# A change to a kernel

A Trainium2 kernel in Tile. Each change is traced through the code before it is run; then its result is given, and at the end why.

## The inputs

From the reference program:

~~~python
kernel_name = 'mk_flamingo_gated_d4_seqx_r4_766c80'
~~~

The reference program's inputs, by name, type and shape:

~~~text
x: float32 [4, 512, 512]
ctx_1024: float32 [4, 512, 256]
fside_BxSx2_0: float32 [4, 512, 2]
g_xattn: float32 [4]
g_ffn: float32 [4]
L0_xattn_Wq: float32 [512, 512]
L0_xattn_bq: float32 [512]
L0_xattn_Wk: float32 [256, 512]
L0_xattn_bk: float32 [512]
L0_xattn_Wv: float32 [256, 512]
L0_xattn_bv: float32 [512]
L0_xattn_Wkv_dca: float32 [256, 1024]
L0_xattn_bkv_dca: float32 [1024]
L0_xattn_qn_w: float32 [32]
L0_xattn_qn_b: float32 [32]
L0_xattn_kn_w: float32 [32]
L0_xattn_kn_b: float32 [32]
L0_xattn_kn_dca_w: float32 [32]
L0_xattn_kn_dca_b: float32 [32]
L0_xattn_Wo: float32 [512, 512]
L0_xattn_bo: float32 [512]
L0_ffn_up_weight: float32 [2048, 512]
L0_ffn_down_weight: float32 [512, 2048]
L0_ffn_up_scale: float32 [2048]
L0_ffn_down_scale: float32 [512]
L0_ffn_output_scale: float32 [1]
L1_xattn_Wq: float32 [128, 256]
L1_xattn_bq: float32 [128]
L1_xattn_Wk: float32 [128, 256]
L1_xattn_bk: float32 [128]
L1_ffn_weight: int8 [512, 512]
L1_ffn_w_scale: float32 [512, 1]
L1_ffn_bias: float32 [512]
L2_xattn_in_proj_w: float32 [512, 256]
L2_xattn_conv_w: float32 [512, 4]
L2_xattn_conv_b: float32 [512]
L2_xattn_x_proj_w: float32 [48, 512]
L2_xattn_dt_proj_w: float32 [512, 16]
L2_xattn_dt_proj_b: float32 [512]
L2_xattn_A_log: float32 [512, 16]
L2_xattn_D: float32 [512]
L2_ffn_gate_w: float32 [8, 512]
L2_ffn_w_gate: float32 [8, 512, 352]
L2_ffn_w_up: float32 [8, 512, 352]
L2_ffn_w_down: float32 [8, 352, 512]
L3_xattn_Wq: float32 [512, 512]
L3_xattn_Wkv: float32 [256, 1024]
L3_xattn_Wout: float32 [512, 512]
L3_xattn_bout: float32 [512]
L3_ffn_Wsh_up: float32 [2, 512, 256]
L3_ffn_Wsh_down: float32 [2, 256, 512]
L3_ffn_Wrt_up: float32 [16, 512, 256]
L3_ffn_Wrt_down: float32 [16, 256, 512]
L3_ffn_W_router: float32 [512, 16]
~~~

## The kernel

This version passes the check below. Parts that the changes do not touch are left out, as marked.

~~~python
import math
from contextlib import ExitStack, contextmanager
import concourse.bass as bass
import concourse.tile as tile
from concourse import mybir
from concourse.masks import make_identity
from concourse._compat import with_exitstack
F32 = mybir.dt.float32
BF16 = mybir.dt.bfloat16
F16 = mybir.dt.float16
I8 = mybir.dt.int8
I32 = mybir.dt.int32
# ... lines 13 to 15 left out
AX = mybir.AxisListType
P = 128
NB = 4
S = 512
D = 512
DC = D // P
TB = S // P
NT = NB * TB
CTX = 256
CC = CTX // P
class Behind:
    def __init__(self):
        self.waiting = []
    def __call__(self, f, *args, more=False):
        if not more:
            self.end()
        self.waiting.append((f, args))
    def end(self):
        for f, args in self.waiting:
            f(*args)
        self.waiting = []
class Net:
    def __init__(self, ctx, tc, a):
        self.nc, self.tc, self.a = tc.nc, tc, a
        self.last = None
        nc = self.nc
        self.const = ctx.enter_context(tc.tile_pool(name="const", bufs=1))
# ... lines 43 to 55 left out
        self.ident = self.const.tile([P, P], F32, name="ident")
# ... lines 57 to 92 left out
    def pools(self, **bufs):
        with ExitStack() as stack:
            for name, n in bufs.items():
                space = {"space": bass.MemoryType.PSUM} if name[0:2] == "ps" else {}
                p = self.tc.tile_pool(name=name, bufs=n, reuse_waits="tile", **space)
                setattr(self, name, stack.enter_context(p))
            yield
# ... lines 100 to 105 left out
    def w(self, name):
        return self.wp.tile([P, 2048], F32, tag="w", name=name)
    def u(self, name):
        return self.up.tile([P, 2048], F32, tag="u", name=name)
    def t(self, name):
        return self.tp.tile([P, 512], F32, tag="t", name=name)
    def s(self, name, n, key=None, dtype=F32):
        return self.sp.tile([P, n], dtype, tag=key or name, name=name)
    def mm(self, name):
        return self.ps1.tile([P, 512], F32, tag="mm", name=name)
    def sc(self, name):
        return self.ps2.tile([P, 2, 512], F32, tag="sc", name=name)
# ... lines 118 to 126 left out
    def lnstats(self, name, tiles, key="", root=True):
# ... lines 128 to 145 left out
        for _ in range(4):
# ... lines 147 to 151 left out
    def ln(self, name, tiles, out=None):
# ... lines 153 to 155 left out
        for i, x in enumerate(tiles):
            xl = out[:, i, :] if out is not None else self.t(f"xl_{name}_{i}")
# ... lines 158 to 162 left out
    def lnT(self, name, b, rows=None, room=None):
        nc = self.nc
        xl = self.ln(name, self.x[b * TB : (b + 1) * TB])
# ... lines 166 to 169 left out
        xT = (room or self.u)(f"xT_{name}").rearrange("p (c n) -> p c n", c=DC)
        for c in range(DC):
            pt = self.mm(f"pt_{name}_{c}")
# ... lines 173 to 178 left out
    def transposed(self, name, src, dst, i=0, tied=False):
        pt = self.mm(f"ptr_{name}")
        for c in range(4):
            ins = self.nc.tensor.transpose(
# ... lines 183 to 187 left out
    def chain(self, out, pairs, tied=False):
        for i, (l, r) in enumerate(pairs):
            ins = self.nc.tensor.matmul(
# ... lines 191 to 201 left out
        self.last = ins
    def together(self, products, after=()):
        tc = self.tc
        for i, (out, l, r, flags) in enumerate(products):
            with ExitStack() as stack:
                if i:
                    stack.enter_context(tc.high_priority())
                ins = self.nc.tensor.matmul(out, lhsT=l, rhs=r, **flags).ins
            self.tie(ins)
            for other in after if i == 0 else ():
                tc.add_manual_dep(
                    ins, other.name,
                    mybir.DependencyInfo(mybir.DependencyClass.Sync, mybir.DependencyReason.DATA),
                    reason="start together",
                )
    def s0(self):
# ... lines 218 to 283 left out
        def pieces(b):
# ... lines 285 to 288 left out
            kT, qT = (self.kq.tile([P, 4, S], F32, tag=k, name=f"s0_{k}_{b}") for k in ("kT", "qT"))
# ... lines 290 to 296 left out
            def kv(k):
# ... lines 298 to 308 left out
                dst = room["k"][:, k * 512 : (k + 1) * 512]
# ... lines 310 to 314 left out
            def turned(k, y, dst, wi):
                pt = self.sc(f"s0_pt{k}_{b}_{y}").rearrange("p i (g n) -> p i g n", g=4)
# ... lines 317 to 326 left out
            def xT(y):
                if y == 0:
                    mv, rs = stats[b]
                    room["xl"] = []
                    for i, x in enumerate(xs):
                        xl = self.t(f"s0_xl_{b}_{i}")
# ... lines 333 to 337 left out
                pt = self.sc(f"s0_ptx_{b}_{y}")
# ... lines 339 to 346 left out
            def query(y):
                if y == 0:
                    small("q")
                pq = self.sc(f"s0_pq_{b}_{y}")
# ... lines 351 to 370 left out
            def short():
# ... lines 372 to 374 left out
                ps = self.sc(f"s0_ld_{b}").rearrange("p i (t n) -> p (i t) n", n=256)
# ... lines 376 to 394 left out
            def shortT():
                pt = self.sc(f"s0_ptw_{b}")
# ... lines 397 to 410 left out
        def second():
# ... lines 412 to 429 left out
            pt = self.sc("s0_ptd")[:, 0, 0 : 4 * n].rearrange("p (g b k) -> p b g k", g=4, b=NB)
# ... lines 431 to 471 left out
        def maxima():
            freed = []
            def turn(b, g, nmx):
# ... lines 475 to 480 left out
                pt = self.ps2.tile([P, TB * P], BF16, tag="sc", name=f"s0_ptm_{b}_{g}")
# ... lines 482 to 489 left out
            waiting = None
            for b in range(NB):
                kT, qT = made[b][0:2]
                for g in range(4):
                    nmx = self.s(f"s0_nmx_{b}_{g}", 16, "s0_nmx")
                    for t in range(TB):
                        for y in range(2):
                            if waiting and t == 1:
                                turn(*waiting)
                                waiting = None
                            ps = self.sc(f"ps_s0_{b}_{g}_{t}_{y}")
                            parts = []
# ... lines 502 to 509 left out
                            def after(ps=ps, nmx=nmx, at=4 * t + 2 * y):
                                with self.tc.high_priority():
                                    i = nc.vector.tensor_reduce(
                                        nmx[:, at : at + 2], ps[:, :, 0:M],
                                        axis=AX.X, op=ALU.max, negate=True,
# ... lines 515 to 517 left out
                    waiting = b, g, nmx
            turn(*waiting)
        behind, later = Behind(), Behind()
        av, sm, oTs = {}, {}, {}
        def weigh(b, g, k, prs):
# ... lines 523 to 528 left out
            def part(out, lhs):
                parts = []
# ... lines 531 to 548 left out
        def summed(b, g, r):
# ... lines 550 to 558 left out
            if g == 3:
                for y in range(2):
                    behind(project, b, y, more=True)
        def project(b, y):
            po = self.sc(f"s0_po_{b}_{y}")
# ... lines 564 to 571 left out
        def flush(what):
            last, what.waiting = what.waiting, []
            for f, args in last:
                f(*args)
# ... lines 576 to 581 left out
        for _ in range(LEAD):
            parts, freed, after = next(beside)
            self.together(parts, freed)
            after()
        for b in range(NB):
            kT, qT = made[b][0:2]
            todo = pieces(b + 1) if b + 1 < NB else []
            room, count = 32 - LEAD, len(todo)
            slot = 0
            for g in range(4):
                for k in range(TB):
                    n = min(P, M - k * P)
                    prs = [None, None]
                    for i in (1, 0):
                        pl = self.ps4.tile([P, 2, S], F32, tag="pl", name=f"pl_s0_{b}_{g}_{k}_{i}")
                        parts, less = [], []
                        for j in (2 * i, 2 * i + 1):
                            rows = slice(32 * j, 32 * (j + 1))
                            out = pl[0:n, j % 2, :]
                            parts.append((
                                out, kT[rows, g, k * P : k * P + n], qT[rows, g, :],
                                dict(start=True, stop=False),
                            ))
                            less.append((
# ... lines 606 to 608 left out
                        more, freed, after = next(beside, None) or ([], [], None)
                        self.together(parts + more, freed)
                        self.together(less)
                        prs[i] = self.up.tile(
                            [P, 2, S], F32, tag="pr", name=f"pr_s0_{b}_{g}_{k}_{i}", bufs=4
                        )
                        nc.scalar.activation(prs[i][0:n], pl[0:n], AF.Exp)
                        if after:
                            after()
                        flush((later, behind)[i])
                        if i == 1:
                            behind(weigh, b, g, k, prs, more=True)
                        slot += 1
                        while todo and (count - len(todo)) * room < slot * count:
                            todo.pop(0)()
            assert not todo
        while behind.waiting:
            flush(behind)
            flush(later)
# ... lines 628 to 631 left out
    def s1(self, states, aside):
# ... lines 633 to 635 left out
        for c in range(DC):
# ... lines 637 to 639 left out
            wu.append(t)
        wd = []
        for c in range(4):
# ... lines 643 to 648 left out
            wd.append(v)
# ... lines 650 to 655 left out
        behind = Behind()
# ... lines 657 to 659 left out
        HT = TB // 2
        def down(i, f2, hT):
            if f2 == 0:
                accs[i] = [self.mm(f"s1_acc_{i}_{t}") for t in range(HT)]
            for j in range(2):
                f = 2 * f2 + j
                for t in range(HT):
                    ins = nc.tensor.matmul(
# ... lines 668 to 672 left out
                    ).ins
                    self.tie(ins)
# ... lines 675 to 679 left out
        for i in range(2 * NB):
            b, cols = i // 2, slice(i % 2 * HT * P, (i % 2 + 1) * HT * P)
            for f2 in range(FC // 2):
# ... lines 683 to 685 left out
                for j in range(2):
                    fs = slice((2 * f2 + j) * P, (2 * f2 + j + 1) * P)
                    self.chain(
                        ph[:, j, :], [(wu[c][:, fs], xTs[b][:, c, cols]) for c in range(DC)],
# ... lines 690 to 692 left out
                behind.end()
# ... lines 694 to 699 left out
                behind(down, i, f2, hT, more=True)
                aside(1)
        behind.end()
    def s2(self, aside):
# ... lines 704 to 708 left out
        for b in range(NB):
            qk = []
            cx = self.context("s2", b)
            for i in range(2):
                pq = self.mm(f"s2_pq_{b}_{i}")
                self.chain(
                    pq,
# ... lines 716 to 721 left out
                nc.vector.tensor_scalar(t, pq, bqk[:, i : i + 1], None, op0=ALU.add)
                qk.append(t)
            aT = self.w(f"s2_aT_{b}").rearrange("p (k n) -> p k n", k=TB)
            for m in range(TB):
# ... lines 726 to 731 left out
                nc.vector.tensor_reduce(nmx, pe, axis=AX.X, op=ALU.max, negate=True)
                at = self.t(f"s2_at_{b}_{m}")
                nc.scalar.activation(at, pe, AF.Exp, bias=nmx, accum_out=sm)
# ... lines 735 to 737 left out
            xT = self.lnT(f"s2_{b}", b, room=self.w)
            aside(2)
            for t in range(TB):
                po = self.mm(f"s2_po_{b}_{t}")
                self.chain(
                    po, [(xT[:, k, t * P : (t + 1) * P], aT[:, k, :]) for k in range(TB)]
                )
                self.residual(b * TB + t, po, self.gx[:, 1:2])
    def s3(self, aside):
        nc, a = self.nc, self.a
        MAGIC = 1.5 * 2.0**23
        w8 = self.wp.tile([P, DC, 128], I32, tag="w", name="s3_w8")
        nc.sync.dma_start(w8, a["s3_wT"].rearrange("(c p) n -> p c n", p=P))
        w = self.wp.tile([P, DC, 512], BF16, tag="w", name="s3_w")
# ... lines 752 to 754 left out
        for b in range(NB):
            xl = self.ln(f"s3_{b}", self.x[b * TB : (b + 1) * TB])
            aside(1)
            isc = self.s(f"s3_isc_{b}", TB, "s3_isc")
            for t in range(TB):
                nc.vector.tensor_reduce(
                    isc[:, t : t + 1], xl[t], axis=AX.X, op=ALU.max, apply_absolute_value=True
# ... lines 762 to 765 left out
            for t in range(TB):
                q = xl[t]
# ... lines 768 to 771 left out
                qb = self.tp.tile([P, 512], BF16, tag="t", name=f"s3_q_{b}_{t}")
                nc.vector.tensor_scalar(qb, q, 127.0, None, op0=ALU.min)
                pt = self.ps1.tile([P, 512], BF16, tag="mm", name=f"s3_pt_{b}_{t}")
                for c in range(DC):
                    cs = slice(c * P, (c + 1) * P)
                    nc.tensor.transpose(pt[:, cs], qb[:, cs], self.ident16)
                qT = self.tp.tile([P, 512], BF16, tag="t", name=f"s3_qT_{b}_{t}")
                self.evict(t, qT, pt)
                po = self.mm(f"s3_po_{b}_{t}")
                self.chain(po, [(qT[:, c * P : (c + 1) * P], w[:, c, :]) for c in range(DC)])
# ... lines 782 to 785 left out
                h = self.tp.tile([P, 512], F16, tag="t", name=f"s3_h_{b}_{t}")
                nc.vector.tensor_tensor(h, r, bias, op=ALU.add)
                self.residual(b * TB + t, h, self.gf[:, 1:2])
    def states(self):
# ... lines 790 to 809 left out
        nc.scalar.activation(am, am, AF.Exp)
        nc.vector.tensor_scalar(am, am, -1.0, None, op0=ALU.mult)
        names = (("dl", 512), ("du", 512), ("u", 512), ("bc", 2 * N), ("y", 512))
        rows = [
            {k: self.dp.tile([n, S], F32, name=f"s4_{k}_{b}") for k, n in names} for b in range(NB)
        ]
        self.out4 = [r["y"] for r in rows]
        pre = lambda name: self.psb.tile([P, S], F32, tag="pre", name=f"s4_{name}")
        def pieces(b):
            part = lambda k, e: rows[b][k][e * P : (e + 1) * P, :]
            room = {}
            def channels(e):
                if e == 0:
                    room["cx"] = self.context("s4", b)
                    room["u"] = self.up.tile([P, EC, S], F32, tag="u4", name=f"s4_u_{b}", bufs=1)
# ... lines 825 to 830 left out
                xp = self.tp.tile([P, S + 3], F32, tag="t", name=f"s4_xp_{b}_{e}")
                nc.gpsimd.memset(xp[:, 0:3], 0.0)
                nc.scalar.copy(xp[:, 3 : S + 3], pi)
                xc = self.t(f"s4_xc_{b}_{e}")
                nc.vector.tensor_scalar(xc, xp[:, 0:S], cw[:, e, 0:1], None, op0=ALU.mult)
                for k in range(1, 4):
                    nc.vector.scalar_tensor_tensor(
                        xc, xp[:, k : S + k], cw[:, e, k : k + 1], xc, op0=ALU.mult, op1=ALU.add
# ... lines 839 to 842 left out
            def low():
# ... lines 844 to 846 left out
                nc.scalar.copy(room["low"][0 : 3 * N], pd)
# ... lines 848 to 855 left out
            def delta(es):
                raw(es[1])
                vs, zs = ([room.pop((k, e)) for e in es] for k in ("v", "z"))
                z1s = [self.t(f"s4_z1_{b}_{e}") for e in es]
                for z, z1 in zip(zs, z1s):
                    nc.scalar.activation(z, z, AF.Exp, scale=-1.0)
# ... lines 862 to 876 left out
        def state(b, e, n, dl, du):
            br, cr, da, h = (
                self.qp.tile([P, S], F32, tag=k, name=f"s4_{k}_{b}_{e}_{n}", bufs=bufs)
                for k, bufs in (("B", 4), ("C", 5), ("da", 2), ("h", 7))
            )
            db = self.psb.tile([P, S], F32, tag="db", name=f"s4_db_{b}_{e}_{n}")
# ... lines 883 to 885 left out
            nc.scalar.activation(da, dl, AF.Exp, scale=am[:, e, n : n + 1])
# ... lines 887 to 889 left out
        def summed(n, hs, y):
            parts = []
            for i, h in enumerate(hs):
                for r in range(2):
                    at = r if i == 0 else 1 - r
                    k = slice(64 * r, 64 * (r + 1))
                    parts.append((
                        y[64 * at : 64 * (at + 1), i, :], self.ident[k, k], h[k, :],
                        dict(start=(n == 0), stop=(n == N - 2)),
                    ))
            self.together(parts)
# ... lines 901 to 904 left out
        def row(k, b, e):
            t = self.qp.tile(
                [P, S], F32, tag=f"r{k}", name=f"s4_r{k}_{b}_{e}", bufs=1 + (k != "u")
# ... lines 908 to 910 left out
        def channels_done(b, e, u, y):
            r, r0 = self.t(f"s4_yr_{b}_{e}"), self.t(f"s4_y0_{b}_{e}")
            nc.scalar.copy(r[0:64], y[64:128, 1, :])
            nc.scalar.copy(r[64:128], y[0:64, 1, :])
            nc.scalar.copy(r0, y[:, 0, :])
# ... lines 916 to 922 left out
        waiting, done, rest = None, None, None
        for b in range(NB):
            todo = pieces(b + 1) if b + 1 < NB else []
            for e in range(EC):
                dl, du = (row(k, b, e) for k in ("dl", "du"))
                y = self.psb.tile([P, 2, S], F32, tag="y", name=f"s4_y_{b}_{e}")
                for n in range(0, N, 2):
                    if waiting:
                        summed(*waiting)
                    hs = [state(b, e, n + i, dl, du) for i in range(2)]
                    waiting = (n, hs, y)
# ... lines 934 to 943 left out
                    if todo and n % 6 == 2:
                        todo.pop(0)()
                    yield
        summed(*waiting)
        channels_done(*done)()
    def s4(self, aside):
        nc = self.nc
        EC = DC
        for b in range(NB):
# ... lines 953 to 961 left out
            for t in range(TB):
                pt = self.mm(f"s4_pt_{b}_{t}")
                for e in range(EC):
                    nc.tensor.transpose(
                        pt[:, e * P : (e + 1) * P], g[:, e, t * P : (t + 1) * P], self.ident
                    )
                self.residual(b * TB + t, pt, self.gx[:, 2:3])
    def top2(self, name, wr, E, keep=None):
        nc = self.nc
        pr = self.mm(f"{name}_pr")
        for b in range(NB):
            xT = self.lnT(f"{name}_{b}", b, rows=self.sorted[name][1])
            if keep is not None:
                keep.append(xT)
            for t in range(b * TB, (b + 1) * TB):
                self.chain(
                    pr[:, t * E : (t + 1) * E],
                    [
                        (xT[:, c, (t % TB) * P : (t % TB + 1) * P], wr[:, c, :])
# ... lines 981 to 989 left out
        big = lambda k: self.sp.tile([P, NT * E], F32, tag=f"top_{k}", name=f"{name}_{k}", bufs=1)
        row = lambda k: self.sp.tile([P, NT], F32, tag=f"row_{k}", name=f"{name}_{k}", bufs=1)
        p, q = three(big("p")), three(big("q"))
        m = row("m")
        nc.vector.tensor_reduce(m, three(pr[:, 0 : NT * E]), axis=AX.X, op=ALU.max, negate=True)
        nc.vector.tensor_tensor(p, three(pr[:, 0 : NT * E]), wide(m), op=ALU.add)
        nc.scalar.activation(p, p, AF.Exp)
        nc.vector.tensor_reduce(m, p, axis=AX.X, op=ALU.add)
# ... lines 998 to 1000 left out
        for i in range(2):
            top = self.const.tile([P, NT], F32, name=f"{name}_top{i}")
            nc.vector.tensor_reduce(top, p, axis=AX.X, op=ALU.max)
            nc.vector.tensor_tensor(q, p, wide(top), op=ALU.is_equal)
            nc.vector.tensor_tensor(q, q, down, op=ALU.mult)
            nc.vector.tensor_reduce(m, q, axis=AX.X, op=ALU.max)
# ... lines 1007 to 1010 left out
            hots.append(hot)
            tops.append(top)
# ... lines 1013 to 1018 left out
    def places(self, name, hots, E):
# ... lines 1020 to 1023 left out
        tmp = lambda k, n: self.sp.tile([P, n], F32, tag=f"pl_{k}", name=f"{name}_{k}", bufs=1)
        room = self.u(f"{name}_room")
        hot, keep, cnt, upto = (room[:, 256 * k : 256 * k + NT * E] for k in range(4))
        nc.vector.tensor_tensor(t3(hot), hots[0], hots[1], op=ALU.add)
        before = self.mm(f"{name}_before")[:, 0 : NT * E]
        inside = self.mm(f"{name}_inside")[:, 0 : NT * E]
        nc.tensor.matmul(before, lhsT=self.tri, rhs=hot, start=True, stop=True)
# ... lines 1031 to 1060 left out
        of = tmp("of", blocks)
        nc.vector.tensor_reduce(of, le, axis=AX.X, op=ALU.add)
        ofi = self.sp.tile([P, blocks], I32, tag="pl_ofi", name=f"{name}_ofi", bufs=1)
        nc.vector.tensor_scalar(ofi, of, float(E - 1), None, op0=ALU.min)
        nc.vector.tensor_tensor(nb, end, nb, op=ALU.subtract)
        nc.vector.tensor_scalar(nb, nb, float(P), None, op0=ALU.mult)
# ... lines 1067 to 1073 left out
        at, blk = tmp("at", 2 * NT), tmp("blk", 2 * NT)
        for i in range(2):
            nc.vector.tensor_tensor(hots[i], hots[i], t3(hot), op=ALU.mult)
            nc.vector.tensor_reduce(
                at[:, i * NT : (i + 1) * NT], hots[i], axis=AX.X, op=ALU.add
            )
        base = tmp("base", blocks)
        nc.vector.tensor_scalar(base, js, float(P), self.fill, op0=ALU.mult, op1=ALU.add)
# ... lines 1082 to 1088 left out
        for i in range(2):
            ts = slice(i * NT, (i + 1) * NT)
            one = self.op.tile([P, NT, P], BF16, tag="one", name=f"{name}_one{i}")
            what = self.op.tile([P, NT, 3, blocks], BF16, tag="what", name=f"{name}_what{i}")
# ... lines 1093 to 1098 left out
            nc.vector.tensor_tensor(
                what[:, :, 0, :],
# ... lines 1101 to 1104 left out
            nc.vector.tensor_scalar(
                what[:, :, 1, :], what[:, :, 0, :], self.pcol, None, op0=ALU.mult
            )
            nc.vector.tensor_tensor(
                what[:, :, 2, :],
                what[:, :, 0, :],
# ... lines 1111 to 1113 left out
            for t in range(NT):
                nc.tensor.matmul(
                    inv,
                    lhsT=one[:, t, :],
                    rhs=what[:, t].rearrange("p a j -> p (a j)"),
# ... lines 1119 to 1131 left out
        to, fr = (
            self.sp.tile([P, blocks], I32, tag=f"pl_{k}", name=f"{name}_{k}", bufs=1)
# ... lines 1134 to 1138 left out
    def fetch(self, name, j, fr):
        t = self.bp.tile([P, D], F32, tag="xb", name=f"{name}_xb_{j}", bufs=5)
        self.nc.gpsimd.indirect_dma_start(
# ... lines 1142 to 1144 left out
            in_offset=bass.IndirectOffsetOnAxis(ap=fr[:, j : j + 1].bitcast(U32), axis=0),
        )
        return t
    def blocks(self, name, places, up, down):
# ... lines 1149 to 1151 left out
        def turned(j):
# ... lines 1153 to 1155 left out
            xT = self.t(f"{name}_xbT_{j}").rearrange("p (c n) -> p c n", c=DC)
            self.transposed(f"{name}_xb_{j}", rows.pop(j), xT, 1, tied=True)
            return xT
        def put(j, po):
            y = self.bp.tile([P, D], F32, tag="yb", name=f"{name}_yb_{j}", bufs=3)
            self.evict(j, y, po)
            i = self.nc.gpsimd.indirect_dma_start(
                out=self.sorted[name][2],
                out_offset=bass.IndirectOffsetOnAxis(ap=to[:, j : j + 1].bitcast(U32), axis=0),
                in_=y,
                in_offset=None,
            )
            for other in done:
                self.tc.declare_no_dep(i.ins, other.ins, reason="rows of their own")
            done.append(i)
        xT, h = turned(0), None
        for j in range(n):
            got = up(j, xT)
            if j + 1 < n:
                xT = turned(j + 1)
            if h is not None:
                put(j - 1, down(j - 1, h))
            h = got
        put(n - 1, down(n - 1, h))
    def expert(self, ofi, j, E):
        return self.nc.sync.value_load(ofi[0:1, j : j + 1], min_val=0, max_val=E - 1)
    def combine(self, name, weights, tiles, out=None):
        ys = self.sorted[name][2][0 : 2 * NT * P, :].rearrange("(i t p) n -> t p i n", i=2, p=P)
        for t in tiles:
            y = self.bp.tile([P, 2, D], F32, tag="y2", name=f"{name}_y2_{t}", bufs=self.y2)
# ... lines 1186 to 1190 left out
    def s5(self):
        nc, a = self.nc, self.a
        E, I = 8, 352
        parts = [(0, P), (P, P), (2 * P, I - 2 * P)]
# ... lines 1195 to 1203 left out
        def up(j, xT):
# ... lines 1205 to 1219 left out
            pg = self.sc(f"pg_s5_{j}")
            for i, ww in enumerate((wg, wu)):
                for k, (lo, n) in enumerate(parts):
                    self.chain(
                        pg[0:n, i, k * P : (k + 1) * P],
                        [(ww[:, c, lo : lo + n], xT[:, c, :]) for c in range(DC)],
# ... lines 1226 to 1228 left out
            last = parts[2][1]
            for rows, cols in ((P, slice(0, 2 * P)), (last, slice(2 * P, 3 * P))):
                nc.scalar.activation(g[0:rows, cols], pg[0:rows, 0, cols], AF.Silu)
                nc.vector.tensor_tensor(
                    g[0:rows, cols], g[0:rows, cols], pg[0:rows, 1, cols], op=ALU.mult
                )
            return g, wd
        def down(j, got):
            g, wd = got
            po = self.mm(f"s5_po_{j}")
            self.chain(
                po, [(g[0:n, k * P : (k + 1) * P], wd[0:n, k, :]) for k, (_, n) in enumerate(parts)],
# ... lines 1241 to 1243 left out
        self.blocks("s5", places, up, down)
        self.wt5 = wt
    def rope(self, name, ps, t, out):
        nc = self.nc
        H = 32
        x = ps.rearrange("p (m h k) -> p m h k", m=2, h=H)
        cos, sin = (v[:, t, :].unsqueeze(1).to_broadcast([P, H, 8]) for v in self.trig)
        for i in range(2):
            tmp = self.t(f"rt_{name}_{i}")[:, 0 : H * 8].rearrange("p (h k) -> p h k", h=H)
            dst = out[:, :, 8 * i : 8 * i + 8]
            nc.vector.tensor_tensor(tmp, x[:, 1, :, :], (sin, cos)[i], op=ALU.mult)
            nc.vector.tensor_tensor(dst, x[:, 0, :, :], (cos, sin)[i], op=ALU.mult)
            nc.vector.tensor_tensor(dst, dst, tmp, op=(ALU.subtract, ALU.add)[i])
    def padded(self, name, n, fill):
        rooms = [
            self.rp.tile([P, 32, 32], F32, tag=f"r{i}", name=f"{name}_r{i}", bufs=1)
            for i in range(n)
        ]
        for r in rooms:
            self.nc.gpsimd.memset(r[:, :, 16:32], 0.0)
# ... lines 1264 to 1278 stand in the diff
        H, HD, VW = 32, 16, self.VW
        pos = self.const.tile([P, NT, 2], F32, name="s6_pos")
        nc.sync.dma_start(pos, a["pos"].rearrange("(t p) k -> p t k", p=P))
        fr = self.const.tile([P, 4], F32, name="s6_fr")
        for i in range(4):
            nc.gpsimd.memset(fr[:, i : i + 1], float(10000.0 ** (-i / 4)))
        self.trig = []
        TAU_HI = 6.28125
        TAU_LO = 2 * math.pi - TAU_HI
        MAGIC = 1.5 * 2.0**23
        for name, shift in (("cos", 0.25), ("sin", 0.0)):
            an = self.const.tile([P, NT * 8], F32, name=f"s6_{name}")
# ... lines 1291 to 1309 left out
            self.trig.append(an.rearrange("p (t k) -> p t k", k=8))
        wkv = self.kp.tile([P, CC, 1024], F32, tag="wkv", name="s6_wkv", bufs=1)
        nc.sync.dma_start(wkv, a["s6_wkv"].rearrange("(c p) n -> p c n", p=P))
        ropes = self.padded("s6_k", 2, 4.0)
        vs = []
        for i in range(2):
# ... lines 1316 to 1320 left out
            vs.append(v)
        self.k6 = [self.dp.tile([P, 8, S], F32, name=f"s6_kd_{b}") for b in range(NB)]
        self.v6 = [self.dp.tile([S, VW], F32, name=f"s6_vd_{b}") for b in range(NB)]
        last = None
        for b in range(NB):
            cx = self.context("s6", b)
            for k in range(TB):
                ks = slice(k * P, (k + 1) * P)
                pkv = self.sc(f"s6_pkv_{b}_{k}")
# ... lines 1330 to 1332 left out
                self.rope(f"k_{b}_{k}", pkv[:, 0, :], b * TB + k, ropes[k % 2])
                v = vs[k % 2]
                nc.scalar.copy(
                    v[:, 0 : H * 17].rearrange("p (h d) -> p h d", d=17)[:, :, 0:16],
                    pkv[:, 1, :].rearrange("p (h d) -> p h d", d=HD),
                )
                nc.sync.dma_start(self.v6[b][ks, :], v)
                if last:
                    self.keyT(*last)
                last = b, k, ropes[k % 2]
                yield
# ... lines 1344 to 1355 stand in the diff
        H, HD, VW = 32, 16, self.VW
        wq = self.w("s6_wq").rearrange("p (c n) -> p c n", c=DC)
        wo = self.w("s6_wo").rearrange("p (c n) -> p c n", c=DC)
        nc.sync.dma_start(wq, a["s6_wq"].rearrange("(c p) n -> p c n", p=P))
        bo = self.bcast("s6_bo", a["s6_bo"])
        ropes = self.padded("s6_q", 2, None)
        halves = lambda k, b: [
            self.kq.tile([P, 4, S], F32, tag=k, name=f"s6_{k}_{b}_{y}") for y in range(2)
# ... lines 1364 to 1369 stand in the diff
        ]
        for v in top:
            nc.gpsimd.memset(v, 0.0)
        def pieces(b):
            kT, qT = halves("kT", b), halves("qT", b)
            va = self.vp.tile([P, TB, VW], F32, tag="v", name=f"s6_v_{b}")
            made[b] = kT, qT, va
            for y in range(2):
                nc.sync.dma_start(kT[y], self.k6[b][:, 4 * y : 4 * y + 4, :])
            nc.sync.dma_start(va, self.v6[b].rearrange("(k p) n -> p k n", p=P))
            xs = self.x[b * TB : (b + 1) * TB]
            room = {}
            cols = lambda k: slice(k * P, (k + 1) * P)
            def xT(y):
                if y == 0:
                    mv, rs = stats[b]
                    room["xl"] = []
                    for i, x in enumerate(xs):
                        xl = self.t(f"s6_xl_{b}_{i}")
                        nc.vector.tensor_scalar(
                            xl, x, mv[:, i, 0:1], rs[:, i : i + 1], op0=ALU.subtract, op1=ALU.mult
# ... lines 1391 to 1408 stand in the diff
                self.combine("s5", self.wt5, range(b * TB, (b + 1) * TB))
                stats[b] = self.lnstats(
# ... lines 1411 to 1422 stand in the diff
                if t:
                    out.append(lambda t=t: queryT(t - 1))
            return out + [lambda: None, lambda: queryT(TB - 1)]
        def maxima():
            freed = []
            def turn(b, g):
                qT = made[b][1][g // 4]
                pt = self.mm(f"s6_ptm_{b}_{g}")
                for t in range(TB):
                    nc.tensor.transpose(
                        pt[:, t * P : (t + 1) * P],
                        top[g % 2][:, t].rearrange("p j k -> p (j k)"),
                        self.ident,
                    )
                nc.vector.tensor_tensor(qT[:, g % 4, :], qT[:, g % 4, :], pt, op=ALU.add)
            waiting = None
            for b in range(NB):
                kT, qT = made[b][0:2]
                for g in range(8):
                    for t in range(TB):
                        for y in range(2):
# ... lines 1444 to 1472 stand in the diff
            va = made[b][2]
            if k == 0:
                avs[g] = self.ps1.tile([P, S], F32, tag="av", name=f"s6_av_{b}_{g}", bufs=1)
            parts = []
            for j in range(4):
                h = 4 * g + j
                parts.append((
                    avs[g][32 * j : 32 * (j + 1), :],
                    va[:, k, 17 * h : 17 * h + 32],
                    prs[j // 2][:, j % 2, :],
                    dict(start=(k == 0), stop=(k == TB - 1)),
                ))
            self.together(parts)
            if k == TB - 1:
                oT = self.t(f"s6_oT_{b}_{g}")
                nc.scalar.copy(oT, avs[g])
                behind(norm, b, g, oT, more=True)
        def norm(b, g, oT):
            if g == 0:
                o4s[b] = self.up.tile([P, TB, D], F32, tag="o", name=f"s6_o_{b}")
            po = self.mm(f"s6_pt_{b}_{g}")
            for t in range(TB):
                ts = slice(t * P, (t + 1) * P)
                nc.tensor.transpose(po[:, ts], oT[:, ts], self.ident)
# ... lines 1497 to 1500 left out
            nc.vector.tensor_tensor(
                o4s[b][:, :, 64 * g : 64 * (g + 1)].rearrange("p t (h d) -> p t h d", d=HD),
# ... lines 1503 to 1506 left out
            if g == 7:
                behind(project, b, 0, more=True)
        def project(b, t):
            oT = self.t(f"s6_oTT_{b}_{t}").rearrange("p (c n) -> p c n", c=DC)
            self.transposed(f"s6_o_{b}_{t}", o4s[b][:, t, :], oT, 1)
            behind(projected, b, t, oT, more=True)
            if t < TB - 1:
                behind(project, b, t + 1, more=True)
# ... lines 1515 to 1524 left out
        for _ in range(LEAD):
            parts, freed, after = next(beside)
            self.together(parts, freed)
            after()
        for b in range(NB):
            kT, qT, _ = made[b]
            todo = pieces(b + 1) if b + 1 < NB else []
            room, count = 64 - LEAD - 2, len(todo)
            slot = 0
            for g in range(8):
                y, gi = g // 4, g % 4
# ... lines 1536 to 1564 stand in the diff
            assert not todo
        while behind.waiting or later.waiting:
            flush(later)
            flush(behind)
    def s7(self, out):
        nc, a = self.nc, self.a
        ESH, ERT, I = 2, 16, 256
        wr = self.const.tile([P, DC, ERT], F32, name="s7_wr")
        nc.sync.dma_start(wr, a["s7_wr"].rearrange("(c p) e -> p c e", p=P))
        xT = []
        hots, tops, m, wide = self.top2("s7", wr, ERT, keep=xT)
        wt = self.gated("s7", hots, tops, m, self.gf[:, 3:4])
        places, ofi = self.places("s7", hots, ERT)
        def weights(name, up, dn):
# ... lines 1579 to 1581 left out
            nc.sync.dma_start(wu, up.rearrange("e (c p) n -> p (e c) n", p=P))
            nc.sync.dma_start(wd, dn.rearrange("e (c p) n -> p (e c) n", p=P))
            return wu, wd
        for e in range(ESH):
            wu, wd = weights(f"sh{e}", a["s7_su"][e : e + 1], a["s7_sd"][e : e + 1])
            for b in range(NB):
                ph = self.sc(f"s7_ph_{e}_{b}")
                for i in range(2):
                    self.chain(
                        ph[:, i, :],
                        [(wu[:, c, i * P : (i + 1) * P], xT[b][:, c, :]) for c in range(DC)],
                    )
                hT = []
                for i in range(2):
                    h = self.t(f"s7_h_{e}_{b}_{i}")
                    nc.scalar.activation(h, ph[:, i, :], AF.Gelu)
                    hT.append(h)
# ... lines 1599 to 1604 left out
        def up(j, xb):
# ... lines 1606 to 1624 left out
        self.blocks("s7", places, up, down)
        self.combine("s7", wt, range(NT), out)
@with_exitstack
def kernel_body(ctx: ExitStack, tc: tile.TileContext, a: dict, out: bass.AP):
    net = Net(ctx, tc, a)
    with net.pools(
        gp=1, cp=1, wp=3, kq=2, vp=2, up=3, bp=3, tp=6, sp=2, ps4=1, ps2=2, ps1=1
    ):
        net.s0()
    with net.pools(cp=2, wp=8, up=2, bp=1, tp=8, sp=2, gp=1, qp=3, ps1=4, psb=1):
        states = net.states()
        def aside(n):
            with tc.high_priority(offset=-4000):
# ... lines 1638 to 1640 left out
        net.s1(states, aside)
        for _ in states:
            pass
    with net.pools(cp=2, kp=1, rp=1, wp=8, bp=2, tp=10, sp=2, ps2=2, ps1=4):
        keys = net.keys()
        def aside(n):
            with tc.high_priority(offset=-400):
                for _ in range(n):
                    next(keys, None)
        net.s2(aside)
        net.s3(aside)
        net.s4(aside)
        for _ in keys:
            pass
# ... lines 1655 to 1661 stand in the diff
        net.s7(out)
def lay_out(i):
    import numpy as np
    i = {k: np.asarray(v) for k, v in i.items()}
    flat = lambda k: i[k].reshape(-1, i[k].shape[-1])
    kv = lambda v: np.moveaxis(v.reshape(-1, 16, 2, 32), 2, 1).reshape(-1, 1024)
    pairs = lambda v: np.moveaxis(v.reshape(-1, 32, 8, 2), 3, 1).reshape(-1, 512)
    xp = np.zeros((512, 80), np.float32)
    for k in range(3):
        xp[:, 32 * k : 32 * k + 16] = i["L2_xattn_x_proj_w"].T[:, 16 * k : 16 * k + 16]
    a = {
        "x": flat("x"),
# ... lines 1674 to 1720 left out
def kernel(**inputs):
# ... lines 1722 to 1731 left out
    out = nc.dram_tensor("out_x", (NB * S, D), F32, kind="ExternalOutput").ap()
# ... lines 1733 to 1735 left out
    return np.asarray(r.results[0]["out_x"]).reshape(NB, S, D)
~~~

## The check

Each version is built for the chip and then run in the instruction-level simulator with its race detector on. The run must end, and the outputs must be finite and agree with the reference within bounds. A version can fail by a data race, a semaphore race, a deadlock, NaN or inf, wrong values, a read of memory that it has not written, or a refusal by the build. The simulator fills memory that was never written with NaN and refuses most reads of bytes that still belong to an earlier tile. Tile gives a tile its slot at its first write; tiles of one tag take their slots in the order in which the code first writes them, while other ready work may be reordered; a deadlock over slots is found when the kernel is built.

## Change 1, to the kernel above

~~~diff
--- before.py
+++ after.py
@@ -1264,15 +1264,10 @@
             if fill:
                 self.nc.gpsimd.memset(r[:, :, 16:17], fill)
         return rooms
-    def headsT(self, name, r, put):
+    def headsT(self, name, r, y, pt):
         v = r.rearrange("p (g h) k -> p g (h k)", g=8)
-        pt = self.sc(f"pt_{name}")
-        for y in range(2):
-            for i in range(4):
-                self.nc.tensor.transpose(
-                    pt[:, y, i * P : (i + 1) * P], v[:, 4 * y + i, :], self.ident
-                )
-        put(pt)
+        for i in range(4):
+            self.nc.tensor.transpose(pt[:, i * P : (i + 1) * P], v[:, 4 * y + i, :], self.ident)
     VW = 32 * 17 + 15
     def keys(self):
         nc, a = self.nc, self.a
@@ -1344,12 +1339,10 @@
         self.keyT(*last)
     def keyT(self, b, k, r):
         kt = self.kp.tile([P, 8, P], F32, tag="kt", name=f"s6_kt_{b}_{k}", bufs=2)
-        self.headsT(
-            f"s6k_{b}_{k}", r,
-            lambda pt: self.nc.scalar.mul(
-                kt.rearrange("p (y g) n -> p y (g n)", y=2), pt, 16**-0.5
-            ),
-        )
+        pt = self.sc(f"pt_s6k_{b}_{k}")
+        for y in range(2):
+            self.headsT(f"s6k_{b}_{k}", r, y, pt[:, y, :])
+        self.nc.scalar.mul(kt.rearrange("p (y g) n -> p y (g n)", y=2), pt, 16**-0.5)
         self.nc.sync.dma_start(self.k6[b][:, :, k * P : (k + 1) * P], kt)
     def s6(self):
         nc, a = self.nc, self.a
@@ -1364,6 +1357,7 @@
         ]
         LEAD = 12
         made, stats = {}, {}
+        bank = lambda name: self.ps3.tile([P, S], F32, tag="sc", name=f"s6_{name}")
         top = [
             self.vp.tile([P, TB, 4, 32], F32, tag=f"top{i}", name=f"s6_top{i}", bufs=1)
             for i in range(2)
@@ -1391,18 +1385,16 @@
                         )
                         room["xl"].append(xl)
                     room["xT"] = self.up.tile([P, DC, S], F32, tag="xT", name=f"s6_xT_{b}")
-                pt = self.sc(f"s6_ptx_{b}_{y}")
-                for i in range(2):
+                for c in (2 * y, 2 * y + 1):
+                    pt = bank(f"ptx_{b}_{c}")
                     for t in range(TB):
-                        nc.tensor.transpose(
-                            pt[:, i, cols(t)], room["xl"][t][:, cols(2 * y + i)], self.ident
-                        )
-                nc.scalar.copy(room["xT"][:, 2 * y : 2 * y + 2, :], pt)
+                        nc.tensor.transpose(pt[:, cols(t)], room["xl"][t][:, cols(c)], self.ident)
+                    nc.scalar.copy(room["xT"][:, c, :], pt)
             def query(t):
                 if b:
                     pq = self.mm(f"s6_pq_{b}_{t}")
                 else:
-                    pq = self.sc(f"s6_pq_{b}_{t}")[:, 0, :]
+                    pq = bank(f"pq_{b}_{t}")
                 self.chain(pq, [(room["xT"][:, c, cols(t)], wq[:, c, :]) for c in range(DC)])
                 self.rope(f"q_{b}_{t}", pq, b * TB + t, ropes[t % 2])
             def results():
@@ -1411,12 +1403,12 @@
                     f"s6_{b}", self.x[b * TB : (b + 1) * TB], f"s6{b}", root=False
                 )
             def queryT(t):
-                def put(pt):
-                    for y in range(2):
-                        nc.scalar.copy(
-                            qT[y][:, :, cols(t)], pt[:, y, :].rearrange("p (g n) -> p g n", g=4)
-                        )
-                self.headsT(f"s6q_{b}_{t}", ropes[t % 2], put)
+                for y in range(2):
+                    pt = bank(f"ptq_{b}_{t}_{y}")
+                    self.headsT(f"s6q_{b}_{t}", ropes[t % 2], y, pt)
+                    nc.scalar.copy(
+                        qT[y][:, :, cols(t)], pt.rearrange("p (g n) -> p g n", g=4)
+                    )
             out = [results, lambda: xT(0), lambda: xT(1)]
             for t in range(TB):
                 out.append(lambda t=t: query(t))
@@ -1444,29 +1436,30 @@
                             if waiting and t == 1:
                                 turn(*waiting)
                                 waiting = None
-                            ps = self.sc(f"ps_s6_{b}_{g}_{t}_{y}")
+                            ps = [bank(f"ps_{b}_{g}_{t}_{y}_{i}") for i in range(2)]
                             parts = []
                             for i in range(2):
                                 rows = slice(32 * (2 * y + i), 32 * (2 * y + i + 1))
                                 parts.append((
-                                    ps[:, i, :],
+                                    ps[i],
                                     qT[g // 4][rows, g % 4, t * P : (t + 1) * P],
                                     kT[g // 4][rows, g % 4, :],
                                     dict(start=True, stop=True),
                                 ))
                             def after(ps=ps, dst=top[g % 2][:, t, 2 * y : 2 * y + 2, 16:17]):
-                                with self.tc.high_priority():
-                                    i = nc.vector.tensor_reduce(
-                                        dst, ps, axis=AX.X, op=ALU.max, negate=True
-                                    )
-                                freed.append(i.ins)
+                                for i in range(2):
+                                    with self.tc.high_priority():
+                                        ins = nc.vector.tensor_reduce(
+                                            dst[:, i], ps[i], axis=AX.X, op=ALU.max, negate=True
+                                        ).ins
+                                    freed.append(ins)
                             yield parts, freed[-2:-1], after
                     waiting = b, g
             turn(*waiting)
         behind, later = Behind(), Behind()
-        avs, o4s = {}, {}
-        def flush(what):
-            last, what.waiting = what.waiting, []
+        avs, o4s, exps = {}, {}, []
+        def flush(what, n=None):
+            last, what.waiting = what.waiting[:n], what.waiting[n:] if n else []
             for f, args in last:
                 f(*args)
         def weigh(b, g, k, prs):
@@ -1536,29 +1529,33 @@
                 for k in range(TB):
                     prs = [None, None]
                     for i in (1, 0):
-                        pl = self.ps4.tile([P, 2, S], F32, tag="pl", name=f"pl_s6_{b}_{g}_{k}_{i}")
+                        pl = [
+                            self.ps3.tile([P, S], F32, tag="pl", name=f"s6_pl_{b}_{g}_{k}_{i}_{j}")
+                            for j in range(2)
+                        ]
                         parts = []
                         for j in (2 * i, 2 * i + 1):
                             rows = slice(32 * j, 32 * (j + 1))
                             parts.append((
-                                pl[:, j % 2, :],
+                                pl[j % 2],
                                 kT[y][rows, gi, k * P : (k + 1) * P],
                                 qT[y][rows, gi, :],
                                 dict(start=True, stop=True),
                             ))
                         more, freed, after = next(beside, None) or ([], [], None)
-                        self.together(parts + more, freed)
+                        self.together(parts + more, list(freed) + exps[-2:-1])
                         prs[i] = self.up.tile(
                             [P, 2, S], F32, tag="pr", name=f"pr_s6_{b}_{g}_{k}_{i}", bufs=4
                         )
-                        nc.scalar.activation(prs[i], pl, AF.Exp)
+                        for j in range(2):
+                            exps.append(nc.scalar.activation(prs[i][:, j, :], pl[j], AF.Exp).ins)
                         if after:
                             after()
                         if i == 1:
                             flush(later)
                             later(weigh, b, g, k, prs, more=True)
                         else:
-                            flush(behind)
+                            flush(behind, 1)
                         slot += 1
                         while i == 0 and todo and (count - len(todo)) * room < slot * count:
                             todo.pop(0)()
@@ -1655,7 +1652,7 @@
     net.y2 = 2
     with net.pools(op=1, ep=4, bp=1, up=3, tp=8, sp=2, ps2=2, ps1=4):
         net.s5()
-    with net.pools(wp=2, kq=4, vp=2, up=1, rp=1, tp=8, bp=1, sp=2, ps4=1, ps2=2, ps1=1):
+    with net.pools(wp=2, kq=4, vp=2, up=1, rp=1, tp=8, bp=1, sp=2, ps3=3, ps1=1):
         net.s6()
     net.y2 = 4
     with net.pools(op=1, wp=6, bp=1, up=6, tp=8, sp=2, ps2=2, ps1=4):
~~~

### Trace

1. The hunks, in order.
 - `headsT(self, name, r, y, pt)`: takes a destination and one half `y`; issues four transposes instead of eight.
 - `keyT`: allocates `pt = self.sc(...)` itself, two `headsT` calls, one `scalar.mul`.
 - `bank`: `[P, S]` F32 from `self.ps3`, tag `sc`, one bank.
 - `xT`, `query`, `queryT`: use `bank` tiles instead of two-bank `sc` tiles.
 - `maxima`: two `bank` tiles per step, two `tensor_reduce`, two entries in `freed`.
 - `flush(what, n=None)` and the new list `exps`.
 - Main loop: `pl` is two one-bank tiles, two Exp activations, an added dependency `exps[-2:-1]`, and `flush(behind, 1)`.
 - Pools of s6: `ps3=3` replaces `ps4=1, ps2=2`.

2. PSUM space. Before: `pl` 1 x 2 banks, `sc` 2 x 2 banks, and `mm` and `av` one each, 8 banks. After: `pool` `ps3` has tags `sc` and `pl`, 3 x 1 each, plus `mm` and `av`, again 8. The name begins with `ps`, so `pools` gives it PSUM space and sets `self.ps3`. The printed s6 code has no `self.sc` or `ps4` left; `keyT` runs from `keys`, in a block that has `ps2=2`. The space closes exactly.

3. `keyT` and `headsT`. For y = 0 and 1 the transposes write `pt[:, y, 0:512]` from `v[:, 4*y + i, :]`, the same 1024 columns as before. The `mul` reads all of `pt` afterwards. `queryT` writes one bank per y and copies it with `g=4, n=128` into `qT[y][:, :, cols(t)]`. Both shapes are `[128, 4, 128]`. Closed.

4. `xT(y)`: c runs over (0, 1) for y = 0 and (2, 3) for y = 1, so all four slices of `room["xT"]` are written before `query` reads them. In `query`, b = 0 uses `bank`, later b use `mm`. Closed.

5. `maxima`. `dst` is `top[...][:, t, 2y:2y+2, 16:17]`, `[P, 2, 1]`; `dst[:, i]` is `[P, 1]`, which fits the reduction of `ps[i]` `[P, 512]`. Does `freed[-2:-1]` still name a useful reduction? Each `after` now adds two. With three slots, step m's second bank reuses the slot of step m-1's first bank, whose reduction is `freed[-2]`. It agrees with the rotation, and an earlier instruction is named, so no backward edge arises.

6. `pl`. Tiles p0, p1 for the first step, p2, p3 for the next: p3 takes p0's slot. `exps[-2]` is the Exp of p0 when step 2 is issued. An empty list slices to nothing. Are the two row tiles of a step in one bank? No: `pl[j % 2]` and `ps[i]` are separate tiles, four banks per `together`. The Trainium skill's PSUM page says different row tiles must not write one bank at once, and this layout respects that within a step. Closed.

7. `flush`. The assignment parses as `(what.waiting[:n]), (what.waiting[n:] if n else [])`. For `flush(later)`, all entries run. For `flush(behind, 1)`, exactly one entry runs per k (at i = 0), where formerly all waiting entries did. Does the queue still run its entries in a usable order?

8. Trace of `behind` at the change from b = 0 to b = 1. `weigh(0, 7, 3)` is in `later` and is run at b = 1, g = 0, k = 0, i = 1; it adds `norm(0, 7)`. In steady state one `norm` arrives per four k, so nothing else is waiting.
 - g0 k0, i = 0: `norm(0,7)` runs, adds `project(0,0)`.
 - g0 k1: `project(0,0)` runs, adds `projected(0,0)` and `project(0,1)`.
 - g0 k2: `projected(0,0)`.
 - g0 k3: `project(0,1)`, adds `projected(0,1)`, `project(0,2)`.
 - g1 k0, i = 1: `weigh(1,0,3)` adds `norm(1,0)`; the queue is `projected(0,1)`, `project(0,2)`, `norm(1,0)`. At i = 0 `projected(0,1)` runs.
 - g1 k1: `project(0,2)` runs and appends behind `norm`: `norm(1,0)`, `projected(0,2)`, `project(0,3)`.
 - g1 k2: `norm(1,0)` runs, with `project(0,3)` still to come.

9. The same trace under the old flush: g0 k2 runs `projected(0,0)`, `project(0,1)`; g0 k3 runs `projected(0,1)`, `project(0,2)`; g1 k0 has `projected(0,2)`, `project(0,3)`, `norm(1,0)` and runs them in that order. There `project(0,3)` precedes `norm(1,0)`. The change reverses the two.

10. What does the reversal touch? `norm` with g = 0 does `o4s[b] = self.up.tile([P, TB, D], F32, tag="o", ...)`, with no `bufs`; the s6 pools have `up=1`. So tag `o` has one slot. `o4s[0]` occupies it until its last reader, `project(0,3)`, which reads `o4s[b][:, t, :]` with t = 3. The first write of `o4s[1]`, the `tensor_tensor` of `norm(1,0)`, must wait for that release.

11. Could the scheduler simply move `project(0,3)` ahead, as other ready work? `project` calls `self.transposed`, which starts with `pt = self.mm(...)`. `norm(1,0)` also has `po = self.mm(f"s6_pt_{b}_{g}")`. Tag `mm` has `ps1=1`, one slot, and its tiles are first written in code order: `po` of `norm(1,0)` at g1 k2, then the `pt` of `project(0,3)`. The transposes into `po` need only `oT`, which `weigh` made, so they are not stopped by tag `o`; `po` takes the slot. It is freed after its readers. The only printed consumer in `norm` is the `tensor_tensor` that writes `o4s[b]`; its inputs stand in left-out lines, but `po` holds the transposed values that this instruction normalises into `o4s`.

12. The cycle: the write into `o4s[1]` waits for slot `o`; slot `o` waits for the transposes of `project(0,3)`; these wait for slot `mm`; slot `mm` waits for `po`'s reader, the write into `o4s[1]`. A different outcome, a silent overwrite of `o4s[0]`, is excluded because the tile's release depends on all its accessors, later ones included.

13. Does the later drain matter? `while behind.waiting or later.waiting` flushes everything and loses no entry, but comes after the cycle. The left-out `projected` could only add entries to the end of the queue, which would delay `project(0,3)` further, not bring it forward.

14. Weighing. The bank split, the shapes and the dependency indices close. The one-at-a-time flush puts `norm(1,0)` before `project(0,3)` on every schedule, with one slot for `o` and one for `mm`. The forecast is a deadlock over slots, found when the kernel is built.

Verdict before the run: it deadlocks (chance of passing: 5 in 100).

### Result

The version deadlocked.

~~~text
DeadlockException: Deadlock detected!
Tile s6_kT_3_0_16768 (needed by I-16773, InstDMACopy from kernel.py::1372) is waiting for a slot of tag 'kT' of pool 'kq' (bufs=4); all of that tag's slots are held by s6_kT_1_0_14144, s6_kT_1_1_14145, s6_kT_2_0_15419, s6_kT_2_1_15420.
Tile s6_v_3_16772 (needed by I-16775, InstDMACopy from kernel.py::1373) is waiting for a slot of tag 'v' of pool 'vp' (bufs=2); all of that tag's slots are held by s6_v_1_14148, s6_v_2_15423.
Tile s6_pq_2_0_15787 (needed by I-15788, InstMatmult from kernel.py::190) is waiting for a slot of tag 'mm' of pool 'ps1' (bufs=1); all of that tag's slots are held by s6_pt_1_0_15779.
Tile s6_o_1_15778 (needed by I-15786, InstTensorTensor from kernel.py::1494) is waiting for a slot of tag 'o' of pool 'up' (bufs=1); all of that tag's slots are held by s6_o_0_14379.
If the tiles on a line above must be live at the same time, raise bufs= for their tag or give some of them another tag.
  line 1730, in kernel: with tile.TileContext(nc) as tc:
~~~

## Trying a fix

Steps 8 to 12 found this fault. `s6_o_1` waits for `s6_o_0` on tag `o`, while `s6_pt_1_0` holds `mm`; `s6_pq_2_0`, `s6_kT_3_0` and `s6_v_3` queue behind. The repair must issue `project(0,3)` before `norm(1,0)`; a cap of two entries suffices.

~~~diff
--- before.py
+++ after.py
@@ -1556,5 +1556,5 @@
                             later(weigh, b, g, k, prs, more=True)
                         else:
-                            flush(behind, 1)
+                            flush(behind, 2)
                         slot += 1
                         while i == 0 and todo and (count - len(todo)) * room < slot * count:
~~~

By g0 k3 `projected(0,1)` and `project(0,2)` have run. At g1 k0 the cap takes `projected(0,2)` and `project(0,3)`; `norm(1,0)` runs at k1, after the last reader of `o4s[0]`. No slot count or space changes. `xT(1)` now precedes that `norm`, but takes `sc`, not `mm`. Remaining risk is a fault in the bank split that the deadlock hid; passing is likely. Chance of passing: 84 in 100.

The patched version passed the check.

The run confirms that the cap of two ends the deadlock and that no second fault shows; the patched version was not run on a chip. The patch cures the fault for the check and gives up the one-entry cap. "must issue" is too strong: a second slot for `o`, if space allows, is a candidate that leaves the order as it is. Plain `flush(behind)` is another candidate, and it does issue `project(0,3)` first. "now precedes" holds against the kernel before the change; in the failing version `xT(1)` already came first.

## Why change 1 failed

The rule that decides the case comes from the check's statement: a tile takes its slot at its first write, and tiles of one tag are first written in code order. The last reader of a one-slot tile must therefore not stand behind the next tile's writer when the reader needs a slot of another tag and the only one is held until that writer has run. Before the change, `flush(behind)` ran everything waiting, which kept the reader ahead of the writer.

On a chip. The build stops while the instructions are being ordered, so no program exists and nothing reaches a chip.

The trace in hindsight. The forecast was right. Steps 8 to 12 decided it. Step 7 is false in "exactly one entry runs per k": at most one runs, none when the queue is empty. Step 5 is false in "step m's second bank reuses the slot of step m-1's first bank" wherever `xT` or `queryT` takes `bank` tiles of tag `sc` between two steps; the outcome does not rest on it. Step 11 is false in "then the `pt` of `project(0,3)`": `s6_pq_2_0` comes between. Batch 2 has 12 pieces, so after slot 14 the test 3 * 50 < 14 * 12 pops `query(0)`, while `project(0,3)` runs only at g2 k0; the cycle stands with it. Step 13 is false in "could only add entries to the end of the queue": `Behind.__call__` without `more` runs `end()` first, and `projected` is left out. Step 11 also rested on left-out lines of `norm`; the message settles that the `tensor_tensor` writing `s6_o_1` is the blocked instruction.

To carry over. When a change limits how many deferred entries run per step, replay the queue across a batch boundary and look for a tile whose writer waits for a slot until a reader that is issued later has run. It is a deadlock if that reader in turn needs a slot of another tag, all of whose slots are held until the writer has run; an earlier issue of the reader or a further slot breaks the cycle.
